# A change to a kernel

A Trainium2 kernel in raw Bass. Each change is traced through the code before it is run; then its result is given, and at the end why.

## The inputs

From the reference program:

~~~python
kernel_name = 'mk_flamingo_gated_d2_seqx_r8_c0c386'
~~~

The reference program's inputs, by name, type and shape:

~~~text
x: float32 [4, 256, 256]
ctx_512: float32 [4, 256, 64]
g_xattn: float32 [2]
g_ffn: float32 [2]
L0_xattn_W_k: float32 [64, 64]
L0_xattn_b_k: float32 [64]
L0_xattn_ln_gamma: float32 [256]
L0_xattn_ln_beta: float32 [256]
L0_ffn_weight: float32 [256, 256]
L0_ffn_scale: float32 [256]
L0_ffn_expert_masks: float32 [32, 256, 256]
L0_ffn_router_w: float32 [32, 256]
L1_xattn_Wq: float32 [64, 64]
L1_xattn_Wk: float32 [64, 64]
L1_xattn_gamma_raw: float32 []
L1_ffn_gate_w: float32 [64, 256]
L1_ffn_gu_w: float32 [64, 128, 256]
L1_ffn_dp_w: float32 [64, 256, 64]
L1_ffn_sh_gate_w: float32 [64, 256]
L1_ffn_sh_up_w: float32 [64, 256]
L1_ffn_sh_down_w: float32 [256, 64]
L1_ffn_sh_gate1_w: float32 [1, 256]
~~~

## The kernel

This version passes the check below. Parts that the changes do not touch are left out, as marked.

~~~python
from contextlib import ExitStack
import concourse.bass as bass
from concourse import mybir
ALU = mybir.AluOpType
ACT = mybir.ActivationFunctionType
F32 = mybir.dt.float32
F16 = mybir.dt.float16
U32 = mybir.dt.uint32
I32 = mybir.dt.int32
AX_X = mybir.AxisListType.X
P = 128
B, S, D = 4, 256, 256
DC = 64
T = B * S // P
HT = T // 2
HN = HT * P
C = D // P
# ... lines 18 to 24 left out
PAIRS = E1 // 2
# ... lines 26 to 35 left out
        self.engine, self.sem, self.n = engine, sem, 0
# ... lines 37 to 40 left out
    def need(self, step):
        self.engine.wait_ge(self.sem, step)
def flamingo_block(nc, x, ctx_t, g_xattn, g_ffn, wk_t, b_k, ln_gamma, ln_beta, w0_t, scale0, masks_t,
                   router_t, wq1_t, wk1_t, gamma_raw, gate_t, gu_t, dp_t, shg_t, shu_t, shd_t, shgate_t, out):
    with ExitStack() as stack:
        def sb(name, shape, dt=F32):
            return stack.enter_context(nc.sbuf_tensor(name, shape, dt))
        def sem(name):
            return stack.enter_context(nc.semaphore(name))
        X = sb("X", [P, T, D])
        XN = sb("XN", [P, T, D])
        Z = sb("Z", [P, T, D])
        SIM = sb("SIM", [P, T, S])
# ... lines 54 to 61 left out
        kvc_t = arena[0:DC, 4096:6144].bitcast(F32)
# ... lines 63 to 77 left out
        kv_t = early[0:DC, 1024:2048]
# ... lines 79 to 83 left out
        x16 = late[:, 0:4096].rearrange("p (h s c n) -> p h s c n", h=2, s=2, c=C)
        w_rows = early[:, 2048:4096].rearrange("p (s n) -> p s n", s=WS)
        w_t = early[0:E1 + 1, 4096:5120].rearrange("p (h n) -> p h n", h=2)
        xn_t = sb("xn_t", [P, 2, C, 2 * P])
# ... lines 88 to 90 left out
        ident = sb("ident", [P, P])
# ... lines 92 to 105 left out
        k_sum = sb("k_sum", [DC, B])
# ... lines 107 to 115 left out
        tg = sb("tg", [P, 5])
        k_mix = sb("k_mix", [P, 4])
# ... lines 118 to 147 left out
        bank = [stack.enter_context(nc.psum_tensor(f"bank{j}", [P, 512], F32)) for j in range(8)]
        ps_kv = [bank[3], bank[4]]
# ... lines 150 to 162 left out
        ps_sym = [bank[1], bank[2]], [bank[1], bank[2]]
# ... lines 164 to 166 left out
        ps_x3t = [bank[0], bank[7]], [bank[2], bank[1]]
        ps_xr = [bank[1], bank[3], bank[1], bank[7]]
        ps_down = [bank[0], bank[7]]
        ps_first = [bank[1], bank[2]]
# ... lines 171 to 180 left out
        gates_done = sem("gates_done")
        var_ready, rstd_ready = sem("var_ready"), sem("rstd_ready")
        mask_ready = sem("mask_ready")
        proj_ready, proj_copied = sem("proj_ready"), sem("proj_copied")
        kvc_ready, gram_ready, gram_copied = sem("kvc_ready"), sem("gram_ready"), sem("gram_copied")
# ... lines 186 to 205 left out
        th_ready, adj_ready, sym_ready = sem("th_ready"), sem("adj_ready"), sem("sym_ready")
        hi_ready, lo_ready = sem("hi_ready"), sem("lo_ready")
        xn3_ready, x3t_ready, x3t_copied = sem("xn3_ready"), sem("x3t_ready"), sem("x3t_copied")
        x16hi_ready, x16_ready = sem("x16hi_ready"), sem("x16_ready")
        logits1_ready, top_ready, exp1_ready = sem("logits1_ready"), sem("top_ready"), sem("exp1_ready")
# ... lines 211 to 214 left out
        silu_ready, gated_ready, inter_ready = sem("silu_ready"), sem("gated_ready"), sem("inter_ready")
        ihi_ready, ilo_ready, ilo1_ready = sem("ihi_ready"), sem("ilo_ready"), sem("ilo1_ready")
        down_ready, first_ready = sem("down_ready"), sem("first_ready")
# ... lines 218 to 224 stand in the diff
        gu_d = gu_t.rearrange("(c p) q n -> p c q n", p=P)
        dp_d = dp_t.rearrange("(q p) n -> p q n", p=P)
        stage_gu = [stage[:, s, 0:512].rearrange("p (c n) -> p c n", c=C) for s in range(2)]
# ... lines 228 to 235 left out
        def _(sp):
            def load_row(dst, src, signal):
                sp.dma_start(dst, src.rearrange("(a d) -> a d", a=1).to_broadcast([P, src.shape[0]])
# ... lines 239 to 252 left out
            sp.dma_start(wk_sb[0:DC, :], wk_t).then_inc(attn_in, 16)
            sp.dma_start(wk_sb[DC:DC + 1, :], b_k.rearrange("(a d) -> a d", a=1)).then_inc(attn_in, 16)
# ... lines 255 to 269 left out
            sp.dma_start(rows_v, zero[:, None, :].to_broadcast([P, ROWS, 2 * D])).then_inc(zero_out, 16)
# ... lines 271 to 285 left out
            def load_weights(h, n, s):
                if isinstance(n, int) and n % NS == 0:
                    for e in range(2):
                        sp.dma_start(w_rows[e * I1 // 2:(e + 1) * I1 // 2, s, :],
                                     w_d[h, E1:E1 + 1, :].to_broadcast([I1 // 2, HN])).then_inc(w_in[s], 16)
# ... lines 291 to 321 left out
        def _(pool):
            steps = Steps(pool, pool_step)
            nc.gpsimd.memset(ctx_sb[DC:DC + 1, :], 1.0).then_inc(ones_set, 1)
# ... lines 325 to 351 left out
            def rsqrt(r, n):
                pool.wait_ge(var_ready, r + 1)
                nc.gpsimd.tensor_tensor(rstd[:, r, 0:n], var_in[:, r, 0:n], minus_half[:, 0:n],
                                        ALU.pow).then_inc(rstd_ready, 1)
            def low_half(q):
                s = q % 2
                pool.wait_ge(hi_ready, q + 1)
                nc.gpsimd.tensor_tensor(gu16[:, q, 1, :, :], stage_gu[s], gu16[:, q, 0, :, :], ALU.subtract)
                nc.gpsimd.tensor_tensor(dp16[:, q, 1, :], stage_dn[s], dp16[:, q, 0, :],
                                        ALU.subtract).then_inc(lo_ready, 1)
# ... lines 362 to 374 left out
            def gather(h):
                pool.wait_ge(y_out, 16 * PIECES * (h + 1))
                for k in range(HT):
                    nc.gpsimd.indirect_dma_start(
                        out=Z[:, HT * h + k, :], out_offset=None, in_=y_d[h],
                        in_offset=bass.IndirectOffsetOnAxis(ap=slot[:, h, k:k + 1], axis=0)
                    ).then_inc(y_in[HT * h + k], 16)
            rsqrt(0, HT)
            pool.wait_ge(shared_hi, 2)
            nc.gpsimd.tensor_tensor(shared16[:, 1, :, :], shared_stage, shared16[:, 0, :, :],
# ... lines 385 to 390 stand in the diff
                                        ALU.subtract).then_inc(rows_ready, 1)
            def add_rows(t):
                pool.wait_ge(zw_ready, t + 1)
                m = steps(nc.gpsimd.tensor_tensor(Z[:, t, :], Z[:, t, :], scale_sb[:, :], ALU.mult))
                steps.need(m)
                nc.gpsimd.tensor_tensor(X[:, t, :], X[:, t, :], Z[:, t, :], ALU.add).then_inc(rows_added, 1)
            def low_step(n, s, m=P):
                pool.wait_ge(inter_ready, n + 1)
                pool.wait_ge(ihi_ready, n + 1)
                nc.gpsimd.tensor_tensor(inter16[0:m, s, 1, :], inter[0:m, s, :], inter16[0:m, s, 0, :], ALU.subtract
                                        ).then_inc(ilo_ready, 1)
            rsqrt(1, HT)
            low_half(0)
            rsqrt(2, HT)
            low_half(1)
# ... lines 406 to 414 stand in the diff
            gather(0)
            pool.wait_ge(late_in, 16 * 4)
# ... lines 417 to 428 stand in the diff
                low_step(n, (n + 1) % 2)
                if n == 10:
# ... lines 431 to 437 stand in the diff
        @block.scalar
        def _(act):
            def copy(dst, src, scale=1.0):
                return nc.scalar.activation(dst, src, ACT.Copy, scale=scale)
            act.dma_start(ctx_sb[0:DC, :], ctx_t).then_inc(ctx_in, 16)
            act.dma_start(wqk_sb[:, 0:DC], wq1_t).then_inc(qk_in, 16)
# ... lines 444 to 450 stand in the diff
                    act.wait_ge(sim_ready, b - 1)
                copy(x_t[:, b % 2, :, :].rearrange("p c n -> p (c n)"), ps_tr[b % 2][:, :]).then_inc(xt0_copied, 1)
            def gram_rows(b):
                act.wait_ge(gram_ready, b + 1)
                copy(gram[:, b, :, :].rearrange("p c n -> p (c n)"), ps_gram[b % 2][:, :]).then_inc(gram_copied, 1)
            def scale_rows(h):
                act.wait_ge(rstd_ready, 2 * h + 1)
                for t in range(HT * h, HT * h + HT):
                    act.wait_ge(sim_used, t + 1)
                    copy(Z[:, t, :], Z[:, t, :], rstd[:, 2 * h, t % HT:t % HT + 1]).then_inc(zr_ready, 1)
            def norm_rows(h, *tiles):
                act.wait_ge(nmr_ready, h + 1)
                act.wait_ge(sim_ready, 2 * h + 2)
                for t in tiles:
                    for dst in (rows16[:, t, 0, :], XN[:, t, :]):
                        last = nc.scalar.activation(dst, X[:, t, :], ACT.Identity, bias=nmr[:, t:t + 1],
                                                    scale=rstd[:, 2 * h + 1, t % HT:t % HT + 1])
                    last.then_inc(hi16_ready, 1)
            def mix_rows(h):
                act.wait_ge(mix_ready, h + 1)
                for t in range(HT * h, HT * h + HT):
                    k = t % HT
                    nc.scalar.activation(Z[:, t, :], X[:, t, :], ACT.Identity, bias=mix[:, 2, k:k + 1],
                                         scale=mix[:, 1, k:k + 1]).then_inc(mixed, 1)
            def softmax_rows(h):
                for t in range(HT * h, HT * h + HT):
                    act.wait_ge(z_ready, h + 1)
                    nc.scalar.activation(Z[:, t, :], Z[:, t, :], ACT.Exp, bias=nmax[:, t:t + 1],
                                         accum_out=den[:, t:t + 1]).then_inc(exp_ready, 1)
            def qk_rows(h):
                for j, dst in enumerate((q_t, k_t)):
                    act.wait_ge(proj_ready, 3 + h)
                    copy(dst, ps_kv[h][j * DC:(j + 1) * DC, :]).then_inc(proj_copied, 1)
            def sim1_rows(h, *ks):
                for k in ks:
                    act.wait_ge(sim1_ready, 2 * h + k + 1)
                    t = 4 * h + 2 * k
                    copy(SIM[:, t:t + 2, :].rearrange("p t n -> p (t n)"), ps_sim1[k][:, :],
                         SIM1_SCALE).then_inc(sim1_copied, 1)
            def high_half(q):
                s = q % 2
                act.wait_ge(stage_in[s], 32 * (q // 2 + 1))
                if q == 4:
                    act.wait_ge(y_ready, PIECES)
                if q == 9:
                    act.wait_ge(y_ready, 2 * PIECES)
                copy(gu16[:, q, 0, :, :], stage_gu[s])
                copy(dp16[:, q, 0, :], stage_dn[s]).then_inc(hi_ready, 1)
# ... lines 499 to 508 left out
            nc.scalar.activation(tg[:, 0:4], gates[:, 0:4], ACT.Tanh).then_inc(act_step, 1)
            nc.scalar.activation(tg[:, 4:5], gates[:, 4:5], ACT.Tanh, scale=0.5).then_inc(gates_done, 1)
            act.wait_ge(small_in, 16 * 3)
            copy(shared16[:, 0, :, :], shared_stage).then_inc(shared_hi, 1)
            copy(shared_dn16[:, 0, :], shared_dn_stage).then_inc(shared_hi, 1)
# ... lines 514 to 518 left out
            def router_rows(h):
                for u in (2 * h, 2 * h + 1):
# ... lines 521 to 523 left out
                    copy(xn_t[:, u % 2, :, :].rearrange("p c n -> p (c n)"), ps_xr[u][:, :]).then_inc(xnt_copied, 1)
            def router_exp(h):
                act.wait_ge(max_ready, h + 1)
                for t in range(HT * h, HT * h + HT):
                    last = nc.scalar.activation(lg[:, t % HT, 0:E0], lg0[:, t % HT, :], ACT.Exp,
                                                bias=nm0[:, t:t + 1], scale=rstd[:, 2 * h + 1, t % HT:t % HT + 1],
                                                accum_out=den1[:, t:t + 1])
# ... lines 531 to 540 left out
            def expert_rows(h, p):
# ... lines 542 to 544 left out
                copy(ys[:, 2 * p:2 * p + 2, :].rearrange("p k d -> p (k d)"), ps_y[p % 2][:, :]).then_inc(y_copied, 1)
# ... lines 546 to 548 left out
            def tanh_rows(h):
                act.wait_ge(rows_ready, HT * (h + 1))
                rows = XN[:, HT * h:HT * h + HT, :].rearrange("p t n -> p (t n)")
# ... lines 552 to 554 left out
                nc.scalar.activation(rows, rows, ACT.Copy, bias=1.0).then_inc(th_ready, 1)
# ... lines 556 to 564 left out
            high_half(3)
# ... lines 566 to 589 left out
            def weigh_rows(*tiles):
                for t in tiles:
                    act.wait_ge(y_in[t], 16)
                    copy(Z[:, t, :], Z[:, t, :], wtop[:, t:t + 1]).then_inc(zw_ready, 1)
            load_rows(1)
            high_half(4)
            high_half(5)
# ... lines 597 to 608 left out
            store_rows(1, 2)
            expert_rows(1, 3)
            routed_rows(1, 5)
# ... lines 612 to 628 stand in the diff
            def top_rows(h):
                for t in range(4 * h, 4 * h + 4):
                    act.wait_ge(top_ready, h + 1)
# ... lines 632 to 634 left out
            def prep_weights(h):
                act.wait_ge(wt_ready, h + 1)
                copy(w_t[:, h, :], ps_prep[0:E1 + 1, :]).then_inc(wt_copied, 1)
            def silu_step(n, s, m=P):
# ... lines 639 to 641 left out
                if m == I1:
                    copy(up_sh[:, :], ps_gate[s][I1:P, :]).then_inc(up_copied, 1)
                nc.scalar.activation(silu[0:m, s, :], ps_gate[s][0:m, :], ACT.Silu).then_inc(silu_ready, 1)
            def high_step(n, s, m=P):
# ... lines 646 to 648 left out
                copy(inter16[0:m, s, 0, :], inter[0:m, s, :]).then_inc(ihi_ready, 1)
# ... lines 650 to 656 left out
            for n in range(2, NS):
                s = (n + 1) % 2
                silu_step(n, s)
# ... lines 660 to 666 stand in the diff
                if n == 5:
                    weigh_rows(HT + 2, HT + 3)
                if n == 6:
                    tanh_rows(1)
                if n == 14:
                    mix_rows(1)
# ... lines 673 to 680 left out
            with act.Fori(0, (PAIRS - 2) // 2) as turn:
# ... lines 682 to 687 left out
        def _(pe):
            mm = nc.tensor.matmul
            def keep_busy(n, dst):
                for _ in range(n):
                    mm(dst.rearrange("p (a b) -> p a b", a=4), ones16[:, :],
                       ones16[:, None, :].to_broadcast([P, 4, P]), start=True, stop=True)
            pe.wait_ge(ones16_set, 1)
            keep_busy(10, bank[7][:, :])
# ... lines 696 to 698 left out
            for h in range(2):
                mm(ps_kv[h][0:DC, :], wk_sb[:, :], ctx_sb[:, h * 512:(h + 1) * 512], start=True, stop=True
                   ).then_inc(proj_ready, 1)
            pe.wait_ge(const_set, 9)
            def transpose_x(b):
# ... lines 704 to 706 left out
                for c in range(C):
                    for k in range(2):
                        last = nc.tensor.transpose(ps_tr[b % 2][:, c * 256 + k * P:c * 256 + (k + 1) * P],
                                                   X[:, 2 * b + k, c * P:(c + 1) * P], ident[:, :])
                last.then_inc(xt0_ready, 1)
            def gram_of(b):
                pe.wait_ge(kvc_ready, b // 2 + 1)
# ... lines 714 to 727 left out
            def router_mean():
                pe.wait_ge(router_in, 16)
                pe.wait_ge(proj_copied, 2)
# ... lines 731 to 733 left out
            def qk(h):
                pe.wait_ge(qk_in, 32)
                pe.wait_ge(proj_copied, 2)
# ... lines 737 to 740 left out
            def sim1(h, *ks):
                pe.wait_ge(proj_copied, 4 + 2 * h)
# ... lines 743 to 767 left out
            def router_x(us):
                for u in us:
# ... lines 770 to 772 left out
                    elif u == 1:
                        pe.wait_ge(proj_copied, 4)
# ... lines 775 to 795 left out
            def ranks(h):
# ... lines 797 to 800 left out
                mm(ps_rank, before16[:, :], oh16[:, :, :].rearrange("p t e -> p (t e)"), start=True, stop=False,
                   skip_group_check=True)
                for i in range(HT - 1):
                    mm(ps_rank[:, (i + 1) * E0:].rearrange("p (t e) -> p t e", e=E0), ones16[:, :],
                       oh16[:, i, None, :].to_broadcast([P, HT - 1 - i, E0]), start=False, stop=(i == HT - 2),
                       skip_group_check=True)
                for i in range(HT):
                    last = mm(ps_count, oh16[:, i, :], ones16[:, 0:1], start=(i == 0), stop=(i == HT - 1))
                last.then_inc(rank_ready, 1)
            def owners(h):
                pe.wait_ge(spare_ready, h + 1)
                mm(ps_prior, n_spare16[:, :], before16[0:E0, 0:E0], start=True, stop=True)
                mm(ps_prior_e, before16[0:E0, 0:E0], n_spare16[:, 0:1], start=True, stop=True).then_inc(prior_ready, 1)
            def owners_of(h):
                pe.wait_ge(started_ready, h + 1)
                mm(ps_owner, ones16[0:E0, 0:E0], started16[:, :], start=True, stop=True).then_inc(owner_ready, 1)
# ... lines 817 to 832 left out
            def experts(h, p, *ks):
                n = PIECES * h + p
                pe.wait_ge(mask_ready, min(2 * p + 2, MB))
                if n < 2:
                    pe.wait_ge(proj_copied, 6)
# ... lines 838 to 844 left out
                for k in ks or (0, 1):
                    for i in range(2 * C):
                        c, s = i // 2, i % 2
                        for j in range(4):
                            e = 4 * (2 * p + k) + j
                            w = m16[:, e, c, :] if e < E0 else wov[h][min(e - E0, SPARE - 1)][:, c, :]
                            last = mm(ps_y[p % 2][CAP * j:CAP * (j + 1), k * D:(k + 1) * D],
                                      xT[:, h, 2 * p + k, c, s, CAP * j:CAP * (j + 1)], w,
# ... lines 853 to 876 stand in the diff
                    for c in range(C):
                        for k in range(2):
                            last = nc.tensor.transpose(ps_x3t[h][u % 2][:, c * 256 + k * P:c * 256 + (k + 1) * P],
                                                       XN[:, 2 * u + k, c * P:(c + 1) * P], ident[:, :])
                    last.then_inc(x3t_ready, 1)
            def prep_logits(h):
                pe.wait_ge(x3t_copied, 2 * h + 2)
                pe.wait_ge(late_in, 16 * 4)
                for k in range(HT):
                    for c in range(C):
                        last = mm(ps_prep[:, k * 80:k * 80 + E1 + 1], xn_t[:, k // 2, c, (k % 2) * P:(k % 2 + 1) * P],
                                  gate_sb[:, c, :], start=(c == 0), stop=(c == C - 1))
                last.then_inc(logits1_ready, 1)
            def prep_wt(h):
                pe.wait_ge(w1_ready, HT * h + HT)
                for k in range(HT):
                    last = nc.tensor.transpose(ps_prep[0:E1 + 1, k * P:(k + 1) * P], w1[:, k, :], ident[:, :])
                last.then_inc(wt_ready, 1)
            SPLIT = ((0, 0), (0, 1), (1, 0))
            def project_shared(s, h):
                k = 0
                for a, b in SPLIT:
                    for c in range(C):
                        last = mm(ps_gate[s][:, :], shared16[:, a, c, :], x16[:, h, b, c, :],
# ... lines 901 to 905 left out
            def project(n, s, q, h):
                for part, (dst, ready) in enumerate(((ps_gate[s], gate_ready), (ps_up[s], up_ready))):
                    k = 0
                    for a, b in SPLIT:
                        for c in range(C):
                            w = gu16[:, bass.ds(q, 1), a, c, part * P:(part + 1) * P].rearrange("p q n -> p (q n)")
                            last = mm(dst[:, :], w, x16[:, h, b, c, :], start=(k == 0), stop=(k == 3 * C - 1))
                            k += 1
                    last.then_inc(ready, 1)
            def first_weights(n, m=P):
                if n == 0:
                    pe.wait_ge(wt_copied, 1)
                    one = ident[0:E1 + 1, E1:E1 + 1].to_broadcast([E1 + 1, I1])
# ... lines 919 to 921 left out
                mm(ps_first[n][0:m, :], one, w_t[:, 0, :], start=True, stop=True).then_inc(first_ready, 1)
            def down(n, s, q, m=P):
# ... lines 924 to 927 left out
                for k in range(HT):
                    dst = ps_down[k // 2][:, (k % 2) * D:(k % 2 + 1) * D]
# ... lines 930 to 936 left out
                    if isinstance(n, int) and n == 2 * NS - 1 and k == HT // 2 - 1:
                        last.then_inc(bank_done, 1)
# ... lines 939 to 942 left out
            def shared_step(h):
                pe.wait_ge(x16_ready, 2 * h + 2)
                if h == 0:
                    pe.wait_ge(shared_set, 2)
                    pe.wait_ge(x3t_copied, 2)
# ... lines 948 to 959 left out
            keep_busy(8, bank[0][:, :])
# ... lines 961 to 963 left out
            keep_busy(4, bank[0][:, :])
            ranks(0)
            keep_busy(2, bank[0][:, :])
            owners(0)
            keep_busy(2, bank[0][:, :])
            owners_of(0)
            keep_busy(36, bank[0][:, :])
# ... lines 971 to 983 left out
            routed_x(0, 5)
            owners(1)
            experts(0, 4, 0)
# ... lines 987 to 999 stand in the diff
            experts(1, 3)
# ... lines 1001 to 1009 stand in the diff
            shared_step(0)
            pair_step(0, 0, 0)
# ... lines 1012 to 1016 left out
            for n in range(3, NS):
# ... lines 1018 to 1026 left out
                if n == 21:
                    symmetric(1, 0)
                if n == 22:
                    symmetric(1, 1)
# ... lines 1031 to 1037 left out
            with pe.Fori(0, (PAIRS - 2) // 2) as turn:
# ... lines 1039 to 1044 left out
        def _(dve):
# ... lines 1046 to 1048 left out
            ROUNDS = -(-TOPK // 8)
            found = {}
            def rounds():
                last = None
                for t in range(T):
                    src = SIM[:, t, :]
# ... lines 1055 to 1067 left out
            used = [0]
            def find(n):
                for _ in range(n):
                    next(finder, None)
                    used[0] += 1
            def adjacency(t):
# ... lines 1074 to 1076 left out
                v.scalar_tensor_tensor(SIM[:, t, :], SIM[:, t, :], t8[:, t, k:k + 1], XN[:, t, :], ALU.is_ge, ALU.mult
                                       ).then_inc(adj_ready, 1)
            def moments(src, t):
                return v.bn_stats(bn[:, t, :], src)
            def norm_request(tiles, sources, mul, eps, wait=lambda t: None):
# ... lines 1082 to 1091 left out
                v.tensor_scalar(var_in[:, r, 0:len(tiles)], mv[:, tiles[0]:tiles[-1] + 1, 1], mul, eps,
                                ALU.mult, ALU.add).then_inc(var_ready, 1)
# ... lines 1094 to 1096 left out
            def x_moments(h):
# ... lines 1098 to 1105 left out
                steps.need(m)
                k = EPS_SIM / (SIM_SCALE * SIM_SCALE)
                steps(v.tensor_scalar(soft_eps[:, tiles[0]:tiles[-1] + 1], mv[:, tiles[0]:tiles[-1] + 1, 1], k, k * EPS,
# ... lines 1109 to 1122 stand in the diff
                    v.tensor_scalar(XN[:, t, :], X[:, t, :], mv[:, t, 0:1], rstd[:, r, k:k + 1],
                                    ALU.subtract, ALU.mult).then_inc(ready, 1)
            def sim_bank(t):
                return ps_sim[t // 2][:, (t % 2) * 256:(t % 2 + 1) * 256]
            def similarity(h):
# ... lines 1128 to 1139 left out
                v.tensor_tensor(var_in[:, r, 0:HT], mv[:, a:z, 1], soft_eps[:, a:z], ALU.add).then_inc(var_ready, 1)
                for t in tiles:
                    if t == HT:
                        dve.wait_ge(shared_set, 2)
                    v.scalar_tensor_tensor(Z[:, t, :], sim_bank(t), mv[:, t, 0:1], gamma_sb[:, :],
                                           ALU.subtract, ALU.mult).then_inc(sim_used, 1)
            def similarity_rows(h):
                tiles = tiles_of(h)
                a, z = tiles[0], tiles[-1] + 1
                for t in tiles:
                    dve.wait_ge(zr_ready, t + 1)
                    m = steps(v.tensor_tensor_reduce(Z[:, t, :], Z[:, t, :], beta_sb[:, :], 1.0, NEG, ALU.add, ALU.max,
                                                     rden[:, t:t + 1]))
                steps.need(m)
                v.tensor_scalar(nmax[:, a:z], rden[:, a:z], -1.0, None, ALU.mult).then_inc(z_ready, 1)
            def attend(h):
# ... lines 1156 to 1160 left out
                m = steps(v.tensor_scalar(rden[:, a:z], rden[:, a:z], tg[:, 0:1], None, ALU.mult))
                steps.need(m)
                for t in tiles:
                    v.scalar_tensor_tensor(X[:, t, :], Z[:, t, :], rden[:, t:t + 1], X[:, t, :],
                                           ALU.mult, ALU.add).then_inc(x1_ready, 1)
# ... lines 1166 to 1173 left out
            def choose(h):
# ... lines 1175 to 1189 left out
                v.tensor_tensor(oh16[:, :, :], iota[:, None, :].to_broadcast([P, HT, E0]),
                                idxf[:, :, None].to_broadcast([P, HT, E0]), ALU.is_equal).then_inc(oh_ready, 1)
# ... lines 1192 to 1207 left out
            def assign_slots(h):
# ... lines 1209 to 1219 left out
                v.scalar_tensor_tensor(slot[:, h, :], place[:, :], float(CAP), rank_off[:, 0, :],
                                       ALU.mult, ALU.add).then_inc(slot_ready, 1)
            def set_owners(h):
                dve.wait_ge(owner_ready, h + 1)
                v.tensor_scalar(spare_e[0:1, h, :], ps_owner[0:1, :], -1.0, None, ALU.add).then_inc(owner_set, 1)
# ... lines 1225 to 1242 left out
            def rows_ask(h):
# ... lines 1244 to 1246 left out
                v.tensor_scalar(var_in[:, rows_mark[1], :], mv[:, HT * h:HT * h + HT, 1], 1.0, EPS, ALU.mult, ALU.add
                                ).then_inc(var_ready, 1)
            def rows_affine(h):
# ... lines 1250 to 1252 left out
                m = steps(v.tensor_scalar(mix[:, 0, :], rstd[:, r, :], k_mix[:, 0:1], None, ALU.mult))
                steps.need(m)
                steps(v.scalar_tensor_tensor(mix[:, 2, :], mv[:, a:z, 0], -1.0, mix[:, 0, :], ALU.mult, ALU.mult))
                v.tensor_scalar(mix[:, 1, :], mix[:, 0, :], 1.0, None, ALU.add).then_inc(mix_ready, 1)
            def rows_mix(h, *tiles):
                for t in tiles or tiles_of(h):
                    dve.wait_ge(mixed, t + 1)
                    dve.wait_ge(sym_ready, t // 2 + 1)
                    row = ps_sym[h][t % HT // 2][:, (t % 2) * D:(t % 2 + 1) * D]
                    rows_mark[0] = steps(v.scalar_tensor_tensor(X[:, t, :], row, k_mix[:, 1:2], Z[:, t, :],
                                                                ALU.mult, ALU.add))
            def rows_mixed(h):
# ... lines 1265 to 1277 left out
                for t in tiles:
                    steps.need(done[t])
                    m = steps(v.bn_aggr(mv[:, t, :], bn[:, t, :]))
# ... lines 1281 to 1290 stand in the diff
                    v.tensor_tensor(x16[:, h, 1, :, a:z], xn_t[:, u % 2, :, :], x16[:, h, 0, :, a:z],
                                    ALU.subtract).then_inc(x16_ready, 1)
            top_mark = {}
            def top_find(h):
                dve.wait_ge(logits1_ready, h + 1)
# ... lines 1296 to 1301 left out
                v.tensor_scalar(nmax[:, HT * h:HT * h + HT], top[:, :, 0], -1.0, None, ALU.mult).then_inc(top_ready, 1)
                for k in range(HT):
                    top_mark[k] = steps(v.match_replace(rep[:, k, :], top[:, k, :], lg[:, k, 0:E1], NEG))
            def top_weigh(h):
                tiles = tiles_of(h)
                a, z = tiles[0], tiles[-1] + 1
                for k, t in enumerate(tiles):
                    steps.need(top_mark[k])
                    dve.wait_ge(exp1_ready, t + 1)
                    m = steps(v.scalar_tensor_tensor(ex1[:, k, :], rep[:, k, :], NEG, ex1[:, k, :],
                                                     ALU.is_equal, ALU.mult, accum_out=den[:, t:t + 1]))
                steps(v.tensor_scalar(w1[:, :, E1], sgt[:, a:z], 0.5, 0.5, ALU.mult, ALU.add))
# ... lines 1314 to 1316 left out
                for k, t in enumerate(tiles):
                    v.tensor_scalar(w1[:, k, 0:E1], ex1[:, k, :], rden[:, t:t + 1], None, ALU.mult
                                    ).then_inc(w1_ready, 1)
            def mask_weights(m):
                dve.wait_ge(mask_in[m], 16 * C)
                w = m16[:, ME * m:ME * (m + 1), :, :]
                for c in range(C):
                    last = v.tensor_tensor(w[:, :, c, :], w[:, :, c, :], tern16[:, c, None, :].to_broadcast([P, ME, D]),
                                           ALU.mult)
# ... lines 1326 to 1335 left out
            v.tensor_tensor(tern16[:, :, :], tern16[:, :, :], w0_sb, ALU.subtract).then_inc(tern_set, 1)
            dve.wait_ge(tern_set, 1)
            dve.wait_ge(const_set, 9)
            v.tensor_copy(pick[:, :, :], ident[0:E1 + 1, 0:2, None].to_broadcast([E1 + 1, 2, I1])).then_inc(pick_set, 1)
            find(6)
            dve.wait_ge(norm_in, 16 * 2)
            similarity(0)
            mask_weights(0)
            similarity_rows(0)
            dve.wait_ge(mean_ready, 1)
# ... lines 1346 to 1356 stand in the diff
            similarity(1)
            attended(0)
            dve.wait_ge(const_set, 9)
            choose(0)
            find(5)
            assign_spares(0)
            find(1)
# ... lines 1364 to 1371 left out
            find(2)
            attended(1)
            find(7)
            choose(1)
            find(2)
            assign_spares(1)
            find(2)
            assign_owners(1)
            assign_slots(1)
            find(2)
            set_owners(1)
            weights_of_rows(1)
            need_of = 2 * ROUNDS - 1
            seen = 0
            def thresholds(n):
                nonlocal seen
                for _ in range(n):
                    find(1)
                    if used[0] == (seen + 1) * need_of:
                        adjacency(seen)
                        seen += 1
# ... lines 1393 to 1399 stand in the diff
            thresholds(2)
            rows_stats(2)
# ... lines 1402 to 1416 stand in the diff
                dve.wait_ge(up_ready, n + 1)
                dve.wait_ge(silu_ready, n + 1)
                if m == I1:
                    dve.wait_ge(up_copied, n // NS + 1)
                up = up_sh[:, :] if m == I1 else ps_up[s][:, :]
                v.tensor_tensor(gated[0:m, s, :], silu[0:m, s, :], up, ALU.mult).then_inc(gated_ready, 1)
            def weigh_step(n, s, m=P, first=False, slot=None, loads=None):
                if slot is None:
# ... lines 1425 to 1436 left out
                v.tensor_tensor(inter[0:m, s, :], gated[0:m, s, :], row, ALU.mult).then_inc(inter_ready, 1)
# ... lines 1438 to 1440 left out
            def low_step(n, s, m=P):
                dve.wait_ge(inter_ready, n + 1)
                dve.wait_ge(ihi_ready, n + 1)
                v.tensor_tensor(inter16[0:m, s, 1, :], inter[0:m, s, :], inter16[0:m, s, 0, :], ALU.subtract
                                ).then_inc(ilo1_ready, 1)
            def final(h):
                dve.wait_ge(bank_done, 1) if h else dve.wait_ge(down_ready, NS)
                for k in range(HT):
                    t = HT * h + k
                    if h and k == HT // 2:
                        dve.wait_ge(down_ready, 2 * NS)
                    v.scalar_tensor_tensor(X[:, t, :], ps_down[k // 2][:, (k % 2) * D:(k % 2 + 1) * D], tg[:, 3:4],
                                           X[:, t, :], ALU.mult, ALU.add).then_inc(out_ready, 1)
            gate_step(0, 1, I1)
            gate_step(1, 0)
            weigh_step(0, 1, I1, first=True)
            weigh_step(1, 0, first=True)
# ... lines 1458 to 1464 stand in the diff
                    rows_ask(1)
                if n == 13:
                    rows_affine(1)
# ... lines 1468 to 1479 left out
                    top_weigh(1)
                while n >= 6 and seen < T and used[0] >= (seen + 1) * need_of:
                    adjacency(seen)
# ... lines 1483 to 1490 stand in the diff
                    n0 = NS + 2 + j
                    gate_up(turn * WS + n0, j % 2, slot=n0 % WS, loads=turn + (n0 // WS + 1))
                    low_step(turn * WS + n0, j % 2)
# ... lines 1494 to 1496 left out
            final(1)
def kernel(**inputs):
# ... lines 1499 to 1502 left out
    laid = {
        "x": a["x"],
        "ctx_t": a["ctx_512"].reshape(B * S, DC).T,
# ... lines 1506 to 1514 left out
        "gu_t": a["L1_ffn_gu_w"].reshape(PAIRS, 2, 2, I1, D).transpose(4, 0, 2, 1, 3).reshape(D, PAIRS, 4 * I1),
# ... lines 1516 to 1525 left out
    out = nc.dram_tensor("out", (B, S, D), F32, kind="ExternalOutput").ap()
# ... lines 1527 to 1529 left out
~~~

## The check

Each version is built for the chip and then run in the instruction-level simulator with its race detector on. The run must end, and the outputs must be finite and agree with the reference within bounds. A version can fail by a data race, a semaphore race, a deadlock, NaN or inf, wrong values, a read of memory that it has not written, or a refusal by the build. The simulator fills memory that was never written with NaN and refuses most reads of bytes that still belong to an earlier tile.

## Change 1, to the kernel above

~~~diff
--- before.py
+++ after.py
@@ -218,7 +218,7 @@
         pick_set, up_copied, ones16_set = sem("pick_set"), sem("up_copied"), sem("ones16_set")
         out_ready, out_done = sem("out_ready"), sem("out_done")
         logits1_copied = sem("logits1_copied")
-        bank_done = sem("bank_done")
+        bank_done, factors_set = sem("bank_done"), sem("factors_set")
         x_d = x.rearrange("b s d -> (b s) d").rearrange("(t p) d -> p t d", p=P)
         out_d = out.rearrange("b s d -> (b s) d").rearrange("(t p) d -> p t d", p=P)
         mask_d = masks_t.rearrange("(c p) (m e o) -> p m c e o", p=P, m=MB, e=ME)
@@ -385,6 +385,13 @@
                                     ALU.subtract).then_inc(shared_set, 1)
             nc.gpsimd.tensor_tensor(shared_dn16[:, 1, :], shared_dn_stage, shared_dn16[:, 0, :],
                                     ALU.subtract).then_inc(shared_set, 1)
+            pool.wait_ge(gates_done, 1)
+            steps(nc.gpsimd.tensor_scalar(k_mix[:, 2:3], tg[:, 4:5], -0.5, 0.5, ALU.mult, ALU.add))
+            m = steps(nc.gpsimd.tensor_scalar(k_mix[:, 3:4], tg[:, 4:5], 0.125, 0.125, ALU.mult, ALU.add))
+            steps.need(m)
+            for k in range(2):
+                last = nc.gpsimd.tensor_tensor(k_mix[:, k:k + 1], k_mix[:, 2 + k:3 + k], tg[:, 1:2], ALU.mult)
+            last.then_inc(factors_set, 1)
             def low_rows(t):
                 pool.wait_ge(hi16_ready, t + 1)
                 nc.gpsimd.tensor_tensor(rows16[:, t, 1, :], XN[:, t, :], rows16[:, t, 0, :],
@@ -406,9 +413,9 @@
             for t in range(HT):
                 low_rows(t)
             scatter(0)
+            rsqrt(3, HT)
             low_half(2)
             low_half(3)
-            rsqrt(3, HT)
             for t in range(HT, T):
                 low_rows(t)
             scatter(1)
@@ -417,12 +424,10 @@
             for t in range(HT):
                 add_rows(t)
             rsqrt(4, HT)
+            rsqrt(5, HT)
+            gather(1)
             low_half(4)
             low_half(5)
-            rsqrt(5, HT)
-            low_half(6)
-            gather(1)
-            low_half(7)
             low_step(0, 1, I1)
             low_step(1, 0)
             for n in range(2, NS):
@@ -431,7 +436,7 @@
                     rsqrt(6, HT)
                 if 4 <= n < 4 + HT:
                     add_rows(n)
-                if 4 <= n < PAIRS - 4:
+                if n < PAIRS - 4:
                     low_half(n + 4)
                 if n == 24:
                     rsqrt(7, HT)
@@ -444,7 +449,10 @@
             act.dma_start(wqk_sb[:, DC:], wk1_t).then_inc(qk_in, 16)
             for h in range(2):
                 act.wait_ge(proj_ready, h + 1)
-                copy(kv_t[:, h * 512:(h + 1) * 512], ps_kv[h][0:DC, :]).then_inc(proj_copied, 1)
+                for b in (2 * h, 2 * h + 1):
+                    last = nc.scalar.activation(kv_t[:, b * S:(b + 1) * S], ps_kv[h][0:DC, (b % 2) * S:(b % 2 + 1) * S],
+                                                ACT.Identity, accum_out=k_sum[:, b:b + 1])
+                last.then_inc(proj_copied, 1)
             def x_rows(b):
                 act.wait_ge(xt0_ready, b + 1)
                 if b >= 2:
@@ -612,17 +620,22 @@
             store_rows(1, 3)
             expert_rows(1, 4)
             store_rows(1, 4)
+            mix_rows(0)
             expert_rows(1, 5)
             store_rows(1, 5)
-            mix_rows(0)
-            high_half(6)
-            high_half(7)
             def prep_rows(h):
+                if h == 0:
+                    act.wait_ge(x3t_ready, 1)
+                    copy(xn_t[:, 0, :, :].rearrange("p c n -> p (c n)"), ps_x3t[0][0][:, :]).then_inc(x3t_copied, 1)
+                    copy(x16[:, 0, 0, :, 0:256], ps_x3t[0][0][:, :].rearrange("p (c n) -> p c n", c=C)
+                         ).then_inc(x16hi_ready, 1)
+                    act.wait_ge(x3t_copied, 2)
+                    copy(x16[:, 0, 0, :, 256:512], xn_t[:, 1, :, :]).then_inc(x16hi_ready, 1)
+                    return
                 for u in (2 * h, 2 * h + 1):
                     act.wait_ge(x3t_ready, u + 1)
-                    if u >= 2:
-                        act.wait_ge(x16_ready, u - 1)
-                        act.wait_ge(logits1_ready, h)
+                    act.wait_ge(x16_ready, u - 1)
+                    act.wait_ge(logits1_ready, h)
                     copy(xn_t[:, u % 2, :, :].rearrange("p c n -> p (c n)"), ps_x3t[h][u % 2][:, :]).then_inc(x3t_copied, 1)
                     act.wait_ge(x3t_copied, u + 1)
                     copy(x16[:, h, 0, :, (u % 2) * 256:(u % 2 + 1) * 256], xn_t[:, u % 2, :, :]).then_inc(x16hi_ready, 1)
@@ -660,7 +673,7 @@
                 if n == NS - 1:
                     prep_weights(1)
                 high_step(n, s)
-                if 4 <= n < PAIRS - 4:
+                if n < PAIRS - 4:
                     high_half(n + 4)
                 if n == 3:
                     weigh_rows(HT, HT + 1)
@@ -853,24 +866,23 @@
                                       start=(i == 0), stop=(i == 2 * C - 1), skip_group_check=True)
                 if k == 1:
                     last.then_inc(y_ready, 1)
-            def symmetric(h, which=None):
-                for k in (0, 1) if which is None else (which,):
-                    pe.wait_ge(adj_ready, 4 * h + 2 * k + 2)
-                    dst = ps_sym[h][k]
-                    if h == 0:
+            def symmetric(h, k, *parts):
+                dst = ps_sym[h][k]
+                for j in parts or (0, 1):
+                    pe.wait_ge(adj_ready, 4 * h + 2 * k + j + 1)
+                    if h == 0 and j == 0:
                         pe.wait_ge(xnt_copied, 4)
                         pe.wait_ge(rank_read, 2)
                         pe.wait_ge(owner_set, 2)
                     if h == 1:
                         pe.wait_ge(wt_copied, 1)
+                    rows = SIM[:, 4 * h + 2 * k + j, :]
+                    mm(dst[:, j * S:(j + 1) * S], ident[:, :], rows, start=(j == 0), stop=True, skip_group_check=True)
                     for i in range(2):
-                        mm(dst[:, i * 256:(i + 1) * 256], ident[:, :], SIM[:, 4 * h + 2 * k + i, :],
-                           start=True, stop=False, skip_group_check=True)
-                        for j in range(2):
-                            last = mm(dst[:, i * 256 + j * P:i * 256 + (j + 1) * P],
-                                      SIM[:, 4 * h + 2 * k + j, i * P:(i + 1) * P], ident[:, :],
-                                      start=False, stop=True, skip_group_check=True)
-                    last.then_inc(sym_ready, 1)
+                        last = mm(dst[:, i * S + j * P:i * S + (j + 1) * P], rows[:, i * P:(i + 1) * P], ident[:, :],
+                                  start=False, stop=True, skip_group_check=True)
+                    if j == 1:
+                        last.then_inc(sym_ready, 1)
             def prep_x3t(h):
                 for u in (2 * h, 2 * h + 1):
                     pe.wait_ge(xn3_ready, 2 * u + 2)
@@ -987,13 +999,13 @@
             owners_of(1)
             experts(0, 4, 1)
             experts(0, 5)
-            keep_busy(8, bank[0][:, :])
             routed_x(1, 0)
             routed_x(1, 1)
             symmetric(0, 0)
             experts(1, 0)
             routed_x(1, 2)
             experts(1, 1)
+            symmetric(0, 1, 0)
             routed_x(1, 3)
             experts(1, 2)
             routed_x(1, 4)
@@ -1001,9 +1013,9 @@
             routed_x(1, 5)
             experts(1, 4)
             experts(1, 5)
-            keep_busy(6, bank[0][:, :])
-            symmetric(0, 1)
-            keep_busy(24, bank[0][:, :])
+            keep_busy(4, bank[0][:, :])
+            symmetric(0, 1, 1)
+            keep_busy(16, bank[0][:, :])
             prep_x3t(0)
             keep_busy(3, bank[5][:, :])
             prep_logits(0)
@@ -1109,14 +1121,12 @@
                                       ALU.mult, ALU.add))
             def center_kv(h):
                 dve.wait_ge(proj_copied, h + 1)
-                kv3 = kv_t[:, h * 512:(h + 1) * 512].rearrange("p (b n) -> p b n", b=2)
-                m = steps(v.tensor_reduce(k_sum[:, 2 * h:2 * h + 2], kv3, AX_X, ALU.add))
-                steps.need(m)
                 m = steps(v.tensor_scalar(k_sum[:, 2 * h:2 * h + 2], k_sum[:, 2 * h:2 * h + 2], 1.0 / S, None, ALU.mult))
                 steps.need(m)
-                v.tensor_tensor(kvc_t[:, h * 512:(h + 1) * 512].rearrange("p (b n) -> p b n", b=2), kv3,
-                                k_sum[:, 2 * h:2 * h + 2, None].to_broadcast([DC, 2, S]), ALU.subtract
-                                ).then_inc(kvc_ready, 1)
+                for b in (2 * h, 2 * h + 1):
+                    last = v.tensor_scalar(kvc_t[:, b * S:(b + 1) * S], kv_t[:, b * S:(b + 1) * S], k_sum[:, b:b + 1],
+                                           None, ALU.subtract)
+                last.then_inc(kvc_ready, 1)
             def normalise(r, h, ready):
                 dve.wait_ge(rstd_ready, r + 1)
                 for k, t in enumerate(tiles_of(h)):
@@ -1281,10 +1291,15 @@
                 steps.need(m)
                 v.tensor_scalar(var_in[:, r, :], mv[:, HT * h:HT * h + HT, 1], 1.0, EPS, ALU.mult, ALU.add
                                 ).then_inc(var_ready, 1)
+            def copy_turned():
+                dve.wait_ge(x3t_ready, 2)
+                v.tensor_copy(xn_t[:, 1, :, :].rearrange("p c n -> p (c n)"), ps_x3t[0][1][:, :]).then_inc(x3t_copied, 1)
             def rows_normalise(h):
                 dve.wait_ge(adj_ready, HT * (h + 1))
                 normalise(rows_mark[1], h, xn3_ready)
             def lows(h):
+                if h == 0:
+                    dve.wait_ge(x3t_copied, 2)
                 for u in (2 * h, 2 * h + 1):
                     dve.wait_ge(x16hi_ready, u + 1)
                     a, z = (u % 2) * 256, (u % 2 + 1) * 256
@@ -1346,11 +1361,6 @@
             v.tensor_tensor(router_c[:, :, :], router_sb[:, :, :], ps_mean[:, None, 0:E0].to_broadcast([P, C, E0]),
                             ALU.subtract).then_inc(router_set, 1)
             dve.wait_ge(gates_done, 1)
-            steps(v.tensor_scalar(k_mix[:, 2:3], tg[:, 4:5], -0.5, 0.5, ALU.mult, ALU.add))
-            m = steps(v.tensor_scalar(k_mix[:, 3:4], tg[:, 4:5], 0.125, 0.125, ALU.mult, ALU.add))
-            steps.need(m)
-            steps(v.tensor_tensor(k_mix[:, 0:1], k_mix[:, 2:3], tg[:, 1:2], ALU.mult))
-            steps(v.tensor_tensor(k_mix[:, 1:2], k_mix[:, 3:4], tg[:, 1:2], ALU.mult))
             mask_weights(1)
             find(2)
             attend(0)
@@ -1393,7 +1403,7 @@
             while used[0] >= (seen + 1) * need_of:
                 adjacency(seen)
                 seen += 1
-            thresholds(HT * need_of - used[0] - 8)
+            thresholds(HT * need_of - used[0] - 12)
             rows_stats(0)
             thresholds(2)
             rows_stats(1)
@@ -1402,15 +1412,18 @@
             thresholds(2)
             rows_stats(3)
             rows_ask(0)
-            thresholds(2)
-            find(2)
+            thresholds(3)
+            dve.wait_ge(factors_set, 1)
             rows_affine(0)
+            thresholds(3)
             rows_mixed(0)
             find(3)
             rows_normalise(0)
-            find(5)
+            find(3)
+            copy_turned()
+            find(1)
             lows(0)
-            find(3)
+            find(2)
             top_find(0)
             top_weigh(0)
             def gate_step(n, s, m=P):
@@ -1458,7 +1471,7 @@
             for n in range(2, NS):
                 s = (n + 1) % 2
                 gate_up(n, s)
-                find(4 if n in (2, 3, 4) or n > 8 else 3)
+                find(4 if n in (2, 3, 4) else 3 if n < 14 else 5)
                 if 7 <= n < 7 + HT:
                     rows_stats(n - 3)
                 if n == 10:
@@ -1483,8 +1496,8 @@
                     seen += 1
             gate_up(NS, 0, I1)
             low_step(NS, 0, I1)
+            final(0)
             gate_up(NS + 1, 1)
-            final(0)
             low_step(NS + 1, 1)
             with dve.Fori(0, (NS - WS + 1) // WS) as turn:
                 for j in range(WS):
~~~

### Trace

1. Hunks in order.
 - Semaphore `factors_set` is added.
 - Pool now builds `k_mix` columns 2, 3, 0, 1 from `tg`; the DVE block goes.
 - Pool: `rsqrt(3)` moves before `low_half(2)`. `rsqrt(5)` and `gather(1)` move before `low_half(4)`. `low_half(6)`, `(7)` move into trips n=2, 3.
 - Act: the kv copy becomes two Identity activations per half, accumulating into `k_sum`. `mix_rows(0)` moves before `expert_rows(1, 5)`. `high_half(6)`, `(7)` move into trips 2, 3. `prep_rows(0)` reads bank[0] twice and leaves bank[7] to DVE.
 - PE: `symmetric` is split by tile j, `symmetric(0, 1, 0)` is issued early, and keep_busy counts change.
 - DVE: `center_kv` is shorter, `copy_turned` is new, `lows(0)` gets a wait, the find counts change, and `final(0)` moves before `gate_up(NS + 1, 1)`.

2. k_mix. Pool waits `gates_done` 1, put on the `tg[:, 4:5]` activation, which follows the one writing `tg[:, 0:4]` on the same FIFO engine. Columns 2 and 3 are covered by `steps.need(m)` before they are read. Only the second product carries `factors_set`. Each Q7 core takes instructions in order and an instruction completes when all eight cores have, so the second's completion implies the first's. DVE waits `factors_set` 1 before `rows_affine(0)` (column 0) and `rows_mix` (column 1). The operands are SBUF fp32, legal on Pool. The DVE keeps `wait_ge(gates_done, 1)` for `attend`. Act raises `gates_done` before `shared_hi`, on which Pool has already waited, so no stall arises.

3. kv. For h=0, b=0, 1: PSUM columns 0:256 and 256:512 go to `kv_t` 0:512, with sums into `k_sum` columns 0, 1. For h=1, b=2, 3 they go to 512:1024 and columns 2, 3. `proj_copied` still rises once per half, on the later activation. Does DVE read `k_sum` too early? It waits `proj_copied` h+1, scales in place, waits `steps.need(m)`, then subtracts a [64,1] fp32 pointer scalar from [64,256]. Scaling columns 0:2 does not meet Act's writes of 2:4. Both `kvc_t` writes are on DVE with the increment on the later. Closed.

4. `rsqrt(3)` waits `var_ready` 4, from `attend(1)`. Could that need `low_half(2)`? Its low halves free a stage slot for pair 4, whose `high_half(4)` follows `load_rows(1)` on Act. The rows of half 1 need `norm_rows(1)`, hence `rstd` row 3. No cycle appears.

5. `rsqrt(5)` before `low_half(4)`: it needs `var_ready` 6 from `rows_mixed(0)`, so `mixed` 4 and `sym_ready` 2. Act reaches `mix_rows(0)` after `high_half(5)`, whose stage slot needs pair 3's low half, issued before. `mix_rows(0)` needs `mix_ready` 1, from `rows_affine(0)`, needing `rsqrt(4)`, which is earlier on Pool. PE reaches `symmetric(0, 1, 1)` after `experts(1, 5)`. With two `ps_y` banks that needs `expert_rows(1, 3)`, ahead of `mix_rows(0)`. Closed. `gather(1)` waits for all stores of half 1; Act issues `store_rows(1, 5)` after `mix_rows(0)`. Closed.

6. Halves 6 and 7: trips n=2, 3 give `high_half(6)`, `(7)` and the same low halves; n=4 continues with 8. The sequence stays gapless to PAIRS-1. Pair 8's stage now waits on Pool trip 2. If SP placed that stage load ahead of weight rows needed by `weigh_step(2)`, a cycle would form; the SP loop is left out, so this stays open without evidence.

7. `symmetric`, bank bits. j=0: `ident` × rows0 with start clears the bank and writes 0:256. The transposed i=0 adds at 0:128; i=1 goes to 256:384, where bits are clear, and overwrites. j=1: rows1 goes to 256:512 with start False, adding at 256:384 and overwriting 384:512. Then i=0 adds at 128:256 and i=1 adds at 384:512. Each block (i, j) holds rows_i block j plus the transpose of rows_j block i, as before. The Trainium skill's PSUM page states exactly this add-or-overwrite by bit. `sym_ready` rises once per k, at j=1.

8. Does anything write bank[2] between parts 0 and 1 of k=1? `keep_busy` uses bank[0]. `experts` writes `ps_y`; its `proj_copied` 6 wait for n<2 suggests banks 3 and 4. `routed_x`'s bank is left out. Rank and owner readers are covered by `rank_read` 2 and `owner_set` 2, waited at j=0. No printed line touches bank[2].

9. Part 0 of k=1 waits `adj_ready` 3. Thresholds: the old sum is -8+2+2+2+2 = 0; the new is -12+2+2+2+3+3 = 0, so all four adjacencies still precede `rows_mixed(0)`. The third falls at 3×need_of finds, before `rows_stats(0)` if need_of is at least 12. TOPK is left out, but `symmetric(1, 1)` at n=22 suggests about 21. Then it depends on no later expert work.

10. Second half's finds: new 3+3+1+2 = 9, trips 2-4 give 12, trips 5-13 give 27, then 5 each: 83 at n=20, 88 at 21, 93 at 22. Old: 85, 89, 93. A need of 84 finishes one trip later, at 21; a need of 92 finishes in trip 22 either way. PE's `symmetric(1, 1)` at 22 leaves DVE's trip 21 runnable as far as printed. The `rows_mix(1)` trip is left out, but it feeds `rsqrt(7)` at n=24.

11. `x3t_copied` now has two incrementers. Act raises it after bank[0], DVE after bank[7], in either order. Could a wait be met by the wrong one? For half 0 every printed wait asks for 2: Act, PE's `prep_logits(0)`, `shared_step`, `lows(0)`. That needs both. Waits of 3 and 4 follow Act's own increments, made after it waited for 2. Closed.

12. `copy_turned` overwrites `xn_t[:, 1]`, last read by PE's router matmuls. `x3t_ready` 2 comes from later PE work, and matmuls complete in order. Its source bank[7] is next written by `down`, after `x3t_copied` 2. Act's `x16` second half reads `xn_t[:, 1]` after 2.

13. Act's second read of bank[0] happens after its `x3t_copied` increment. Can PE overwrite bank[0] meanwhile? The next `keep_busy` uses bank[5]; then comes `prep_logits(0)`, and `ps_down` (banks 0, 7) comes after `pe.wait_ge(x16_ready, 2 * h + 2)`. `x16_ready` 2 follows DVE's `x16hi_ready` waits, the first being on that very read. Closed, with `ps_prep`'s bank left out.

14. DVE and Act cross-wait: DVE runs `copy_turned` before `lows(0)`, and needs only `x3t_ready` 2. PE gives it after `xn3_ready` 4 from `rows_normalise(0)`, earlier on DVE. No cycle.

15. `final(0)` waits `down_ready` NS. `down` of NS-1 needs Pool's low step NS-1, while DVE has already done `low_step(NS)`. Act's `inter16[1]` for NS+1 needs that down finished anyway. No need for `gate_up(NS + 1)` shows.

16. Weighing: no printed fault. The riskiest new access is Act's second read of bank[0], closed by the `x16_ready` wait in `shared_step`. The remaining risks are SP's order (step 6) and `routed_x`'s bank (step 8), both unseen. The forecast is a pass.

Verdict before the run: it passes the check (chance of passing: 80 in 100).

### Result

The version passed the check. It also gave the right result on a Trainium2 chip.

## Why change 1 passed

A near version failed with a data race:

~~~text
PsumBankConflict: PSUM bank conflict (core 0): DVE READ(bank7) and the earlier Activation READ(bank7) both use PSUM bank 7, partitions 0-31, and nothing orders them: the earlier instruction is Activation instruction #138 and engine DVE is only synchronized with Activation instructions through #133.
Prior Instruction I-1563 : ACT Activation wait:S[x3t_ready]>=2 out=[dt.float16@early_set+256:[[10240, 128], [512, 2], [1, 256]]] in=[dt.float32@bank7_set:[[512, 128], [1, 512]], 0, 1, 0] func=ActivationFunctionType.Copy  update:S[x16hi_ready]++1
[cut]
~~~

From that version to this one:

~~~diff
--- before.py
+++ after.py
@@ -628,8 +628,8 @@
                     act.wait_ge(x3t_ready, 1)
                     copy(xn_t[:, 0, :, :].rearrange("p c n -> p (c n)"), ps_x3t[0][0][:, :]).then_inc(x3t_copied, 1)
-                    for u in range(2):
-                        act.wait_ge(x3t_ready, u + 1)
-                        copy(x16[:, 0, 0, :, u * 256:(u + 1) * 256],
-                             ps_x3t[0][u][:, :].rearrange("p (c n) -> p c n", c=C)).then_inc(x16hi_ready, 1)
+                    copy(x16[:, 0, 0, :, 0:256], ps_x3t[0][0][:, :].rearrange("p (c n) -> p c n", c=C)
+                         ).then_inc(x16hi_ready, 1)
+                    act.wait_ge(x3t_copied, 2)
+                    copy(x16[:, 0, 0, :, 256:512], xn_t[:, 1, :, :]).then_inc(x16hi_ready, 1)
                     return
                 for u in (2 * h, 2 * h + 1):
~~~

The place most easily broken is bank[7], which holds `ps_x3t[0][1]`. `copy_turned` has DVE read it into `xn_t[:, 1, :, :]`, and Act also needs the same values for the second half of `x16`. Both engines could start as soon as `x3t_ready` reaches 2.

In the near version they did. Act's loop over `ps_x3t[0][u]` read bank[7] after `x3t_ready` 2, while DVE's copy waited only for `x3t_ready` 2. The message names that pair: Activation I-1563 reading bank 7 and a DVE read of bank 7, with DVE synchronized with Activation only through #133 while the Act read is #138. It names no DVE instruction id; the copy in `copy_turned` is the likely one.

Here Act's second copy reads SBUF, `xn_t[:, 1, :, :]`, after `act.wait_ge(x3t_copied, 2)`. Act's own increment supplies one and DVE's the other, so a value of 2 needs both, and DVE's write has landed. Act no longer reads bank[7] in this half, leaving DVE its only reader.

The deciding rule is on the Trainium skill's PSUM page and in the message: two engines may not access one bank and quadrant at once, two reads included. The page measured ScalarE-read against VectorE-read as a collision on trn2. The near version's effect on a chip is not run. This version ran correctly on one.

The trace in hindsight. The forecast was right. Steps 11 to 13 decided it: `x3t_copied` 2 needs both engines, "Act's `x16` second half reads `xn_t[:, 1]` after 2", and bank[0] is held until `x16_ready` 2. The read-against-read bank conflict was never named; step 1 only notes that bank[7] is left to DVE. Steps 6, 8, 13 and 15 leaned on left-out lines, and step 9 guessed the need from a trip number. The pass settles, for the simulator, the doubts about SP's load order and about `routed_x`'s bank.

To carry over. When a PSUM evacuation is split between ScalarE and VectorE, list every reader of each bank, since two unordered reads of one bank and quadrant already conflict. If both engines need the data, let one read the bank and the other take the SBUF copy after a wait that the first engine's increment must complete.
